# A change to a kernel

A Trainium2 kernel in raw Bass. Each change is traced through the code before it is run; then its result is given, and at the end why.

## The inputs

From the reference program:

~~~python
kernel_name = 'mk_conv_preact_d2_conv_nchw256_r2_3f93f1'
~~~

The reference program's inputs, by name, type and shape:

~~~text
x: float32 [2, 128, 32, 32]
L0_conv_Wq: float32 [8, 16, 16]
L0_conv_bq: float32 [8, 16]
L0_conv_Wk: float32 [8, 16, 16]
L0_conv_bk: float32 [8, 16]
L0_conv_Wv: float32 [8, 16, 16]
L0_conv_bv: float32 [8, 16]
L0_conv_Wp: float32 [8, 16, 16]
L0_conv_bp: float32 [8, 16]
L1_conv_conv_w: float32 [128, 1, 7, 7]
L1_conv_conv_b: float32 [128]
L1_conv_ln_g: float32 [128]
L1_conv_ln_b: float32 [128]
L1_conv_w1: float32 [128, 512]
L1_conv_b1: float32 [512]
L1_conv_w2: float32 [512, 128]
L1_conv_b2: float32 [128]
~~~

## The kernel

This version passes the check below. Parts that the changes do not touch are left out, as marked.

~~~python
from contextlib import ExitStack
import concourse.bass as bass
from concourse import mybir
F32 = mybir.dt.float32
BF16 = mybir.dt.bfloat16
F32R = mybir.dt.float32r
ACT = mybir.ActivationFunctionType
ALU = mybir.AluOpType
AX = mybir.AxisListType
P = 128
B = 2
HEADS, D = 8, 16
SIDE = 32
N = SIDE * SIDE
T = B * HEADS
NT = N // P
HALF = N // 2
PARTS = 2
TERMS = 3
STACK = TERMS * D
ROWS = STACK + PARTS
MAXIMA, VALUES = 64, 0
CELLS = 3
Q_ORDER = (0, 0, 1)
K_ORDER = (0, 1, 0)
SCALE = float(D) ** -0.5
VW = 32
PR = 4
KS = 7
PAD = KS // 2
WIDE = SIDE + 2 * PAD
PADDED = WIDE * WIDE
SHIFTS = 4
CG = P // SHIFTS
GROUPS = P // CG
SPAN = 2
TAPS = GROUPS * KS * SPAN
HID = 4 * P
FC = HID // P
PE_RUNS = (7, 10)
DVE_TAPS = (12, 14)
PE_TAPS = tuple(n // SPAN * KS + n % SPAN * SHIFTS for n in PE_RUNS)
PE_ROWS = tuple(-(-n // SPAN) for n in PE_RUNS)
POOL_TAPS = KS * KS - PE_TAPS[0] - DVE_TAPS[0]
PIECES = ((0, 0, N), (1, 0, HALF), (1, HALF, N))
OUTPUTS = PIECES[:-1] + ((1, HALF, HALF + N // 4), (1, HALF + N // 4, N))
SPLIT = tuple(max(SIDE // 2, SIDE // 2 + n - 1 - PAD) for n in PE_ROWS)
TOP = tuple(n + PAD for n in SPLIT)
GN_EPS = 1e-5
LN_EPS = 1e-6
(C_GROUP, C_WQ, C_WK) = range(0, 3 * P, P)
(V_BQ, V_BK, V_BP, V_CB, V_G, V_B, V_B2, V_B1) = range(3 * P, 3 * P + 8)
C_SOON = V_B1 + FC
(C_WV, C_WP, C_ID, C_CENTRE, C_MEAN, C_ONES, C_MASK) = range(C_SOON, C_SOON + 7 * P, P)
C_TAPS = C_MASK + CG
C_CONV = C_TAPS + TAPS
C_END = C_CONV + KS * KS
SUMS_INSIDE = 2 * (2 * KS - 2)
AHEAD = 2 * NT - 3
LATER = 2
UT_AT = 128
GN_AT = 384
TURN_AT = 4
BANKS = (4, 5, 7)
FINISH = {(HEADS, 6): ("oc", 0), (HEADS + 1, 0): ("oc", 1), (HEADS + 1, 2): ("proj", 0), (HEADS + 1, 6): ("proj", 1),
          (T - 2, 4): ("mean",), (T - 2, 6): ("var",)}
def uses_of_banks():
    uses = []
    for n in range(T * NT):
        t, j = divmod(n, NT)
        uses += [("half", n, c) for c in range(2)]
        if j == TURN_AT:
            uses.append(("turn", t))
        if (t, j) in FINISH:
            uses.append(FINISH[t, j])
    return uses
def cell_of(t):
    return t % CELLS * N
def build(nc, x, wpack, bvrow, ones3, w1, w2, out):
    pad_dram = nc.dram_tensor("pad_dram", (P, PADDED + SHIFTS), F32, kind="Internal").ap()
# ... lines 81 to 83 left out
    with ExitStack() as ctx:
        def sb(name, shape, dt=F32):
            return ctx.enter_context(nc.sbuf_tensor(name, shape, dt))
        def sem(name):
            return ctx.enter_context(nc.semaphore(name))
        xs = sb("xs", [P, B, N])
        xn = sb("xn", [P, B, N])
        w = sb("w", [P, C_END])
        bv = sb("bv", [P, 1])
        bout = sb("bout", [P, 1])
        hl = sb("hl", [P, B, 2, PARTS, N], F32R)
# ... lines 95 to 99 left out
        va = sb("va", [P, T * NT * VW])
# ... lines 101 to 130 left out
        ps = ctx.enter_context(nc.psum_tensor("ps", [P, 8, HALF], F32))
        sm = [ps[:, 2 * i:2 * i + 2, :].rearrange("p a n -> p (a n)") for i in range(2)]
        st = [ps[:, b, :] for b in (4, 5)]
        pv = ps[:, 6, :]
        mi = ps[:, 7, :]
        def bank(*use):
            return ps[:, bank_of[use], :]
        def mt_of(s):
            return (bank("turn", s - 1) if s else mi)[0:PARTS * NT, 0:P]
        def ut_of(t):
            return (bank("turn", t + 1) if t + 1 < T else mi)[:, UT_AT:UT_AT + 2 * P]
        def otp_of(t):
            return (us[:, t % 2, :] if t < T - 2 else ut_of(t)).rearrange("p (k q v) -> p q k v", q=4, v=VW)
        halves = [hl[:, b, :, :, :].rearrange("p i r n -> p (i r n)").bitcast(F32) for b in range(B)]
        spare = halves[1]
# ... lines 146 to 154 left out
        lower = ps[:, 4:6, :].rearrange("p a n -> p (a n)")
        upper = ps[:, 6:8, :].rearrange("p a n -> p (a n)")
        projected = [sm, [upper, lower]]
        conv_out = sm[0]
        centred = sm[1]
        mlp_out = lower
        lnb = mi[:, GN_AT + 4 * B + 1:GN_AT + 4 * B + 1 + FC]
        def var_out(k):
            return sm[0][:, 0:quarter(k)] if k == 0 else pv[:, P * k:P * k + quarter(k)]
        def scale_out(k):
            return sm[0] if k == 0 else mi
        def quarter(k):
            return (PIECES[k][2] - PIECES[k][1]) // 4
        def tiles(k):
            return (PIECES[k][2] - PIECES[k][1]) // P
        def var_turned(k):
            return sm[0][:, HALF:HALF + NT] if k == 0 else pv[:, 3 * P + NT * k:3 * P + NT * k + tiles(k)]
# ... lines 172 to 175 left out
        ones = w[:, C_ONES:C_ONES + P]
        def vec(c, n=1):
            return w[:, c:c + n]
        def image(tile):
            return tile.rearrange("p (a c) -> p a c", c=SIDE)
        def window(k, tap):
            _, lo, hi = PIECES[k]
            dy, dx = tap // KS, tap % KS
            return xpad[:, 0:PADDED].rearrange("p (a c) -> p a c", c=WIDE)[
                :, lo // SIDE + dy:hi // SIDE + dy, dx:dx + SIDE]
        def weight(tap):
            return w[:, C_CONV + tap:C_CONV + tap + 1]
        made = {}
        def S(name, b=None):
            full = name if b is None else f"{name}_{b}"
            if full not in made:
                made[full] = sem(full)
            return made[full]
# ... lines 194 to 197 left out
        mt_done = sem("mt_done")
# ... lines 199 to 208 left out
        def gn_out(n, k):
            where = bank(("mean", "var")[k]) if n == B else mi
            return where[:, GN_AT + 2 * n + k:GN_AT + 2 * n + k + 1]
        def gn_half(v, n, c, source, *arrived):
            v.wait_ge(*arrived)
            nc.vector.bn_stats(gn_tiles[n][0][:, 6 * c:6 * c + 6],
                               source[:, c * HALF:(c + 1) * HALF]).then_inc(S("gn_stats"), 1)
        def gn_aggregate(v, n):
            v.wait_ge(S("gn_stats"), 2 * n + 2)
            nc.vector.bn_aggr(gn_tiles[n][1][:, :], gn_tiles[n][0][:, :]).then_inc(S("gn_chan"), 1)
        def gn_spread(v, n):
            _, chan, dev, spread, _, _, mean = gn_tiles[n]
            v.wait_ge(S("gn_mean"), n + 1)
            v.wait_ge(S("gn_chan"), n + 1)
            nc.vector.tensor_copy(mean[:, :], gn_out(n, 0)).then_inc(S("gn_mean2"), 1)
            v.wait_ge(S("gn_mean2"), n + 1)
            nc.vector.tensor_tensor(dev[:, :], chan[:, 0:1], mean[:, :], ALU.subtract).then_inc(S("gn_dev"), 1)
            v.wait_ge(S("gn_dev"), n + 1)
            nc.vector.scalar_tensor_tensor(out=spread[:, :], in0=dev[:, :], scalar=dev[:, 0:1], in1=chan[:, 1:2],
                                           op0=ALU.mult, op1=ALU.add).then_inc(S("gn_spread"), 1)
        def gn_vareps(v, n):
            v.wait_ge(S("gn_var"), n + 1)
            nc.vector.tensor_scalar(gn_tiles[n][4][:, :], gn_out(n, 1), GN_EPS, None, ALU.add)\
                .then_inc(S("gn_ve"), 1)
        def gn_shift(v, n):
            rs, mean = gn_tiles[n][5:7]
            v.wait_ge(S("gn_rstd"), n + 1)
            nc.vector.tensor_scalar(nshift[:, n - B:n - B + 1], mean[:, 0:1], rs[:, 0:1], -1.0, ALU.mult, ALU.mult)\
                .then_inc(S("gn_shift"), 1)
        def gn_apply(v, n, source, dest, done):
            rs, mean = gn_tiles[n][5:7]
            v.wait_ge(S("gn_rstd"), n + 1)
            nc.vector.tensor_scalar(dest, source, mean[:, 0:1], rs[:, 0:1],
                                    ALU.subtract, ALU.mult).then_inc(done, 1)
        def gn_pe_mean(t, n):
            t.wait_ge(S("gn_chan"), n + 1)
            nc.tensor.matmul(gn_out(n, 0), group, gn_tiles[n][1][:, 0:1], start=True, stop=True)\
                .then_inc(S("gn_mean"), 1)
        def gn_pe_var(t, n):
            t.wait_ge(S("gn_spread"), n + 1)
            nc.tensor.matmul(gn_out(n, 1), group, gn_tiles[n][3][:, :], start=True, stop=True)\
                .then_inc(S("gn_var"), 1)
        def gn_pool(g, n):
            ve, rs = gn_tiles[n][4:6]
            g.wait_ge(S("gn_ve"), n + 1)
            nc.gpsimd.tensor_tensor(rs[:, :], ve[:, :], power[:, 0:1], ALU.pow).then_inc(S("gn_rstd"), 1)
        def stack(queue, i, t, n, blocks=range(TERMS)):
            order, dst = ((Q_ORDER, qs), (K_ORDER, ks))[i]
            queue.wait_ge(S(f"part{i}{n}", t // HEADS), 2 - t // HEADS)
            h = t % HEADS
            for g in blocks:
                if order[g] == n:
                    queue.dma_start(
                        dst[MAXIMA + g * D:MAXIMA + (g + 1) * D, cell_of(t):cell_of(t) + N].bitcast(F32),
                        hl[h * D:(h + 1) * D, t // HEADS, i, n, :].bitcast(F32)).then_inc(S("stack", t), 16)
        def whole_stack(queue, t):
            for n in range(PARTS):
                for i in range(2):
                    stack(queue, i, t, n)
        def second_stack(queue, t):
            queue.wait_ge(S("stack", t), 16 * 2 * TERMS)
            cols = slice(cell_of(t), cell_of(t) + N)
            for side in (qs, ks):
                queue.dma_start(side[VALUES:VALUES + STACK, cols].bitcast(F32),
                                side[MAXIMA:MAXIMA + STACK, cols].bitcast(F32)).then_inc(S("second", t), 16)
        inner = xpad[:, 0:PADDED].rearrange("p (a c) -> p a c", c=WIDE)[:, PAD:PAD + SIDE, PAD:PAD + SIDE]
        def x1_rows(b, lo, hi):
            return (image(x1[:, 0, :]) if b == 0 else inner)[:, lo // SIDE:hi // SIDE, :]
        def ends(b, h):
            return ((0, TOP[b] * WIDE), (TOP[b] * WIDE, (SIDE + PE_ROWS[b] - 1) * WIDE))[h]
        def fill_directly(queue, h, shifts):
            lo, hi = ends(1, h)
            queue.wait_ge(S("xpad", 1), h + 1)
            for half in range(2):
                queue.wait_ge(S(f"conv{half}", 0), 1)
            for s in shifts:
                for g in range(GROUPS):
                    queue.dma_start(xr[s * CG:(s + 1) * CG, g, lo:hi], xpad[g * CG:(g + 1) * CG, lo + s:hi + s])\
                        .then_inc(S(f"rep{h}", 1), 16)
        @block.sync
        def _(sp):
# ... lines 290 to 292 left out
            sp.dma_start(w[:, 0:C_SOON], wpack[:, 0:C_SOON]).then_inc(S("w_soon"), 16)
            sp.dma_start(xs[:, 1, :], x[1]).then_inc(S("x_1"), 16)
            sp.dma_start(w[:, C_SOON:C_END], wpack[:, C_SOON:C_END]).then_inc(S("w"), 16)
            sp.dma_start(bv[:, :], bvrow.rearrange("a p -> p a")).then_inc(S("bv"), 16)
            sp.dma_start(w1s[:, :], w1).then_inc(S("w1"), 16)
            for n in range(PARTS):
                stack(sp, 0, 0, n)
            stack(sp, 1, 0, 0, (2,))
            stack(sp, 1, 0, 1)
            whole_stack(sp, 1)
            second_stack(sp, 0)
            sp.dma_start(w2s[:, :, :], w2.rearrange("(f p) c -> p f c", p=P)).then_inc(S("w2"), 16)
            sp.wait_ge(S("minus"), 1)
            sp.dma_start(
                ks[VALUES + STACK:VALUES + ROWS, :].bitcast(F32).rearrange("p (a n) -> p a n", n=N),
                minus[:, :].rearrange("p (a n) -> p a n", a=1).broadcast_to([PARTS, CELLS, N])).then_inc(S("kones"), 16)
            whole_stack(sp, 2)
            second_stack(sp, 1)
            def row_max(s):
                sp.wait_ge(mt_done, s + 1)
                sp.dma_start(qs[VALUES + STACK:VALUES + ROWS, cell_of(s):cell_of(s) + N].bitcast(F32)
                             .rearrange("r (i p) -> r i p", p=P),
                             mrows[:, s % 2, :].bitcast(F32)).then_inc(s_mrow[s % 2], 16)
            def next_stacks(t):
                if t + 2 < T:
                    sp.wait_ge(s_ready, NT * t)
                    whole_stack(sp, t + 2)
                if t >= 2:
                    sp.wait_ge(st_ready, 2 * NT * (t - 1))
                second_stack(sp, t + 1)
            def send_pad(b, h):
                lo, hi = ends(b, h)
                sp.wait_ge(S("xpad", b), h + 1)
                sp.dma_start(pad_dram[:, lo + h * (SHIFTS - 1):hi + SHIFTS - 1],
                             xpad[:, lo + h * (SHIFTS - 1):hi + SHIFTS - 1]).then_inc(S(f"pad_sent{h}", b), 16)
            def fill(b, h):
                lo, hi = ends(b, h)
                sp.wait_ge(S(f"pad_sent{h}", b), 16)
                for s in range(SHIFTS):
                    sp.dma_start(xr[s * CG:(s + 1) * CG, :, lo:hi],
                                 pad_dram[:, lo + s:hi + s].rearrange("(g c) n -> c g n", c=CG))\
                        .then_inc(S(f"rep{h}", b), 16)
# ... lines 335 to 353 left out
        def _(g):
            nc.gpsimd.memset(power[:, :], -0.5).then_inc(S("power"), 1)
            nc.gpsimd.memset(zeros[:, :], 0.0).then_inc(S("power"), 1)
            nc.gpsimd.memset(warm[:, :], 0.0).then_inc(S("warm"), 1)
            nc.gpsimd.memset(va[:, :], 0.0).then_inc(S("va0"), 1)
            g.wait_ge(S("va0"), 1)
            nc.gpsimd.memset(va[:, :].rearrange("p (t v) -> p t v", v=VW)[:, :, D:D + 1], 1.0).then_inc(S("va0"), 1)
            nc.gpsimd.memset(minus[:, :], -1.0).then_inc(S("minus"), 1)
            g.wait_ge(S("power"), 2)
# ... lines 363 to 365 left out
            def split_max(s):
                r = s % 2
                if s >= 2:
                    g.wait_ge(mt_ready, s - 1)
                g.wait_ge(max_done, NT * s + NT)
                high, low = (mparts[:, r, n * NT:(n + 1) * NT] for n in range(PARTS))
                nc.gpsimd.tensor_copy(high, mx[:, r, :]).then_inc(m_step, 1)
                g.wait_ge(m_step, 2 * s + 1)
                nc.gpsimd.tensor_tensor(low, mx[:, r, :], high, ALU.subtract).then_inc(m_step, 1)
            def low_part(i):
                g.wait_ge(S(f"part{i}0", 1), 1)
                g.wait_ge(S(f"copied{i}"), 1)
                nc.gpsimd.tensor_tensor(hl[:, 1, i, 1, :], hl[:, 1, i, 1, :].bitcast(F32), hl[:, 1, i, 0, :].bitcast(F32),
                                        ALU.subtract).then_inc(S(f"part{i}1", 1), 1)
            split_max(0)
            for i in range(2):
                low_part(i)
            split_max(1)
            nc.gpsimd.memset(xpad[:, :], 0.0).then_inc(S("xpad0"), 1)
            nc.gpsimd.tensor_tensor(
                wt[:, :, :], w[:, C_TAPS:C_CONV].rearrange("p (m a) -> p m a", a=1).broadcast_to([P, TAPS, CG]),
                w[:, C_MASK:C_MASK + CG].rearrange("p (a c) -> p a c", a=1).broadcast_to([P, TAPS, CG]),
                ALU.mult).then_inc(S("wt"), 1)
            g.wait_ge(S("w1"), 16)
            nc.gpsimd.tensor_scalar(w1g[:, :], w1s[:, :], vec(V_G), 0.0, ALU.mult, ALU.add).then_inc(S("w1g"), 1)
            def added(out, a, b):
                n = steps[0]
                if n:
                    g.wait_ge(S("inside"), n)
                else:
                    g.wait_ge(S("w"), 16)
                if b is None:
                    nc.gpsimd.tensor_scalar(out, a, 1.0, 0.0, ALU.mult, ALU.add).then_inc(S("inside"), 1)
                else:
                    nc.gpsimd.tensor_tensor(out, a, b, ALU.add).then_inc(S("inside"), 1)
                steps[0] += 1
            def sums_inside(line, tap, spread, middle):
                added(line(0), tap(PAD), tap(PAD + 1))
                for d in range(PAD + 2, KS):
                    added(line(0), line(0), tap(d))
                for i in range(PAD):
                    added(line(i + 1), line(i), tap(PAD - 1 - i))
                added(spread, middle, None)
                added(line(SIDE - 1), tap(0), tap(1))
                for d in range(2, PAD + 1):
                    added(line(SIDE - 1), line(SIDE - 1), tap(d))
                for i in range(PAD - 1):
                    added(line(SIDE - 2 - i), line(SIDE - 1 - i), tap(PAD + 1 + i))
            steps = [0]
            def rows_inside():
                sums_inside(lambda a: rowsums[:, a, :], lambda d: w[:, C_CONV + d * KS:C_CONV + (d + 1) * KS],
                            rowsums[:, PAD + 1:SIDE - PAD, :],
                            rowsums[:, PAD:PAD + 1, :].broadcast_to([P, SIDE - 2 * PAD - 1, KS]))
            def taps_inside():
                sums_inside(lambda c: image(inside)[:, :, c], lambda d: rowsums[:, :, d],
                            image(inside)[:, :, PAD + 1:SIDE - PAD],
                            image(inside)[:, :, PAD:PAD + 1].broadcast_to([P, SIDE, SIDE - 2 * PAD - 1]))
            def pad_image():
                g.wait_ge(S("xpad0"), 1)
                g.wait_ge(S("projected"), 2)
                nc.gpsimd.tensor_tensor(inner, image(xs[:, 0, :]), image(oc[:, 0, :]), ALU.add).then_inc(S("xpad", 0), 2)
                g.wait_ge(S("xpad", 0), 2)
                nc.gpsimd.tensor_copy(image(x1[:, 0, :]), inner).then_inc(S("x1", 0), 1)
# ... lines 429 to 441 left out
            def ln_pow(k):
                g.wait_ge(S("ln_ve"), k + 1)
                nc.gpsimd.tensor_tensor(rstd[:, k, 0:tiles(k)], vareps[:, k, 0:tiles(k)], power[:, 0:tiles(k)],
                                        ALU.pow).then_inc(S("ln_rstd"), 1)
# ... lines 446 to 451 left out
            pad_image()
            g.wait_ge(S("stack", HEADS - 1), 16 * 2 * TERMS)
            conv_taps(0, 2)
            split_max(T - 4)
# ... lines 456 to 468 left out
        def _(a):
# ... lines 470 to 473 left out
            def values(b):
                a.wait_ge(S("projv", b), 1)
                for c in range(2):
                    for j in range(4):
                        last = nc.scalar.activation(
                            va[:, :].rearrange("p (t j v) -> p j t v", j=NT, v=VW)
                            [:, 4 * c + j, b * HEADS:(b + 1) * HEADS, 0:D],
                            st[c][:, j * P:(j + 1) * P].rearrange("p (h d) -> p h d", d=D), ACT.Copy)
                last.then_inc(S("va", b), 1)
            def copy_max(s):
                a.wait_ge(mt_ready, s + 1)
                if s >= 2:
                    a.wait_ge(s_mrow[s % 2], 16 * (s // 2))
                nc.scalar.activation(mrows[:, s % 2, :], mt_of(s), ACT.Copy).then_inc(mt_done, 1)
            for i in range(2):
                for c in range(2):
                    a.wait_ge(S(f"proj{i}", 0), c + 1)
                    cols = slice(c * HALF, (c + 1) * HALF)
                    nc.scalar.activation(hl[:, 0, i, 0, cols], sm[i][:, cols], ACT.Identity, bias=vec(V_BQ + i))\
                        .then_inc(S(f"part{i}0", 0), 1)
            stack(nc.scalar, 1, 0, 0, (0,))
            values(0)
            for i in range(2):
                a.wait_ge(S(f"proj{i}", 1), 2)
                nc.scalar.activation(hl[:, 1, i, 0, :], projected[1][i], ACT.Identity, bias=vec(V_BQ + i))\
                    .then_inc(S(f"part{i}0", 1), 1)
                nc.scalar.activation(hl[:, 1, i, 1, :].bitcast(F32), projected[1][i], ACT.Identity, bias=vec(V_BQ + i))\
                    .then_inc(S(f"copied{i}"), 1)
            copy_max(0)
            values(1)
            def copy_u(t):
                a.wait_ge(pv_done, NT * t + NT)
                if t >= 2:
                    a.wait_ge(ot_ready, t - 1)
                nc.scalar.activation(u[:, t % 2, :], out_v, ACT.Copy).then_inc(u_ready, 1)
            def head(t, also={}):
                for j in range(NT):
                    n = NT * t + j
                    for c in range(2):
                        a.wait_ge(st_ready, 2 * n + c + 1)
                        if c == 0 and n >= PR:
                            a.wait_ge(pv_done, n - PR + 1)
                        nc.scalar.activation(pr[:, n % PR, c * HALF:(c + 1) * HALF], bank("half", n, c), ACT.Exp,
                                             scale=SCALE).then_inc(exp_done, 1)
                    if j == LATER - 1 and t:
                        copy_u(t - 1)
                    if j == TURN_AT and t + 1 < T:
                        copy_max(t + 1)
                        if t:
                            copy_turned(t - 1)
                    if j in also:
                        also[j]()
            def copy_turned(t):
                if t >= 2:
                    a.wait_ge(ot_done, t - 1)
                nc.scalar.activation(us[:, t % 2, :], ut_of(t), ACT.Copy).then_inc(us_ready, 1)
            def copy_oc(c):
                a.wait_ge(S("ot_T", 0), c + 1)
                nc.scalar.activation(oc[:, 0, c * HALF:(c + 1) * HALF], bank("oc", c), ACT.Copy).then_inc(S("oc", 0), 1)
            def copy_proj(c):
                a.wait_ge(S("bout"), 1)
                a.wait_ge(S("projp", 0), c + 1)
                nc.scalar.activation(oc[:, 0, c * HALF:(c + 1) * HALF], bank("proj", c), ACT.Identity, bias=bout[:, 0:1])\
                    .then_inc(S("projected"), 1)
            def border(b):
                rs, mean = gn_tiles[B + b][5:7]
                a.wait_ge(S("gn_shift"), b + 1)
                a.wait_ge(S("inside"), SUMS_INSIDE)
                if b:
                    a.wait_ge(S("scale"), 1)
                nc.scalar.activation(diag[:, :], inside[:, :], ACT.Identity, bias=vec(V_CB), scale=nshift[:, b:b + 1])\
                    .then_inc(S("border"), 1)
            def ln_square(k):
                b, lo, hi = PIECES[k]
                a.wait_ge(S("centred"), k + 1)
                nc.scalar.activation(sq[b][:, lo:hi], centred[:, lo:hi], ACT.Square).then_inc(S("sq"), 1)
            def ln_centred(k):
                b, lo, hi = PIECES[k]
                nc.scalar.activation(yc[b][:, lo:hi], centred[:, lo:hi], ACT.Copy).then_inc(S("yc"), 1)
# ... lines 553 to 556 left out
            def gelus(k, first=0, end=FC):
                b, lo, hi = PIECES[k]
                for f in range(first, end):
                    a.wait_ge(S("hid"), FC * k + f + 1)
                    a.wait_ge(S("b1"), 1)
                    nc.scalar.activation(hid[b][:, f, lo:hi], sm[f % 2][:, lo:hi], ACT.Gelu,
                                         bias=b1s[:, f:f + 1]).then_inc(S("gelu"), 1)
            copy_u(T - 1)
            ln_centred(0)
            a.wait_ge(S("ot_T", 1), 1)
            nc.scalar.activation(oc[:, 1, 0:HALF], lower[:, 0:HALF], ACT.Copy).then_inc(S("oc", 1), 1)
            gelus(0)
            a.wait_ge(S("rep0", 1), 16 * SHIFTS * GROUPS)
# ... lines 570 to 579 left out
        def _(v):
            def low_part(i, c):
                v.wait_ge(S(f"part{i}0", 0), c + 1)
                cols = slice(c * HALF, (c + 1) * HALF)
                nc.vector.scalar_tensor_tensor(out=hl[:, 0, i, 1, cols], in0=sm[i][:, cols], scalar=vec(V_BQ + i),
                                               in1=hl[:, 0, i, 0, cols].bitcast(F32), op0=ALU.add, op1=ALU.subtract)\
                    .then_inc(S(f"part{i}1", 0), 1)
            for c in range(2):
                gn_half(v, 0, c, xs[:, 0, :], S(f"x_half{c}"), 16)
            gn_aggregate(v, 0)
            gn_spread(v, 0)
            gn_vareps(v, 0)
            gn_apply(v, 0, xs[:, 0, :], xn[:, 0, :], S("xn", 0))
            for c in range(2):
                gn_half(v, 1, c, xs[:, 1, :], S("x_1"), 16)
            gn_aggregate(v, 1)
            v.wait_ge(S("w_soon"), 16)
            low_part(0, 0)
            gn_spread(v, 1)
            low_part(0, 1)
            low_part(1, 0)
            gn_vareps(v, 1)
            low_part(1, 1)
            gn_apply(v, 1, xs[:, 1, :], xn[:, 1, :], S("xn", 1))
            v.wait_ge(S("value_bias"), 1)
            nc.vector.tensor_tensor(bout[:, :], mi[:, GN_AT + 4 * B:GN_AT + 4 * B + 1], vec(V_BP), ALU.add)\
                .then_inc(S("bout"), 1)
            v.wait_ge(S("lnb"), 1)
            nc.vector.tensor_tensor(b1s[:, :], lnb, vec(V_B1, FC), ALU.add).then_inc(S("b1"), 1)
            def maxima(s, i):
                v.wait_ge(s_ready, NT * s + (i + 1))
                if i == 0 and s >= 2:
                    v.wait_ge(m_step, 2 * s - 2)
                nc.vector.tensor_reduce(mx[:, s % 2, i:i + 1], sm[(NT * s + i) % 2], AX.X, ALU.max).then_inc(max_done, 1)
            def normalise(t):
                r = t % 2
                if t < T - 2:
                    v.wait_ge(us_ready, t + 1)
                else:
                    v.wait_ge(ot_ready, t + 1)
                nc.vector.reciprocal(rden[:, r, :, :], otp_of(t)[:, :, :, D]).then_inc(rd_ready, 1)
                v.wait_ge(rd_ready, t + 1)
                nc.vector.tensor_tensor(
                    ot[:, :, t * D:(t + 1) * D].rearrange("p (q k) d -> p q k d", k=2),
                    otp_of(t)[:, :, :, 0:D],
                    rden[:, r, :, :].rearrange("p q (k a) -> p q k a", a=1).broadcast_to([P, 4, 2, D]), ALU.mult).then_inc(ot_done, 1)
            def head(t, also={}):
                for j in range(NT):
                    maxima(*divmod(NT * t + j + AHEAD, NT))
                    if j == TURN_AT and t:
                        normalise(t - 1)
                    if j in also:
                        also[j]()
            def conv_taps(k, lo, hi=None):
                b, first, end = PIECES[k]
                before = DVE_TAPS[b] * (k - b)
# ... lines 636 to 664 left out
            def ln_copy(k):
                v.wait_ge(S("ln_var"), k + 1)
                nc.vector.tensor_copy(variance[:, k, 0:quarter(k)], var_out(k)).then_inc(S("ln_row"), 1)
            def ln_eps(k):
                v.wait_ge(S("ln_turned"), k + 1)
                nc.vector.tensor_scalar(vareps[:, k, 0:tiles(k)], var_turned(k), LN_EPS, None, ALU.add)\
                    .then_inc(S("ln_ve"), 1)
            def ln_diag(k):
                v.wait_ge(S("ln_rstd"), k + 1)
                if k:
                    v.wait_ge(S("scale"), k)
                nc.vector.tensor_tensor(
                    diag[:, 0:tiles(k) * P].rearrange("p (i c) -> p i c", c=P),
                    ident.rearrange("p (a c) -> p a c", a=1).broadcast_to([P, tiles(k), P]),
                    rstd[:, k, 0:tiles(k)].rearrange("p (i a) -> p i a", a=1).broadcast_to([P, tiles(k), P]), ALU.mult)\
                    .then_inc(S("diag"), 1)
            def ln_apply(k):
                b, lo, hi = PIECES[k]
                v.wait_ge(S("scale"), k + 1)
                v.wait_ge(S("yc"), k + 1)
                nc.vector.tensor_tensor(yn[:, b, lo:hi], yc[b][:, lo:hi], scale_out(k)[:, 0:hi - lo], ALU.mult)\
                    .then_inc(S("yn"), 1)
            def output(k):
                for b, lo, hi in OUTPUTS[k:] if k == len(PIECES) - 1 else OUTPUTS[k:k + 1]:
                    v.wait_ge(S("mlp"), k + 1)
                    nc.vector.scalar_tensor_tensor(out=image(fin[b][:, lo:hi]), in0=image(mlp_out[:, lo:hi]),
                                                   scalar=vec(V_B2), in1=x1_rows(b, lo, hi),
                                                   op0=ALU.add, op1=ALU.add).then_inc(S("fin"), 1)
            def residual_padded(c):
                lo, hi = (0, SPLIT[1] * SIDE) if c == 0 else (SPLIT[1] * SIDE, N)
                if c == 0:
                    v.wait_ge(S("pool_tap"), POOL_TAPS)
                    v.wait_ge(S("dve_tap", 0), DVE_TAPS[0])
                    for h in range(2):
                        v.wait_ge(S(f"pad_sent{h}", 0), 16)
                    v.wait_ge(S("projp", 1), 2)
                nc.vector.scalar_tensor_tensor(out=inner[:, lo // SIDE:hi // SIDE, :], in0=image(lower[:, lo:hi]),
                                               scalar=bout[:, 0:1], in1=image(xs[:, 1, lo:hi]),
                                               op0=ALU.add, op1=ALU.add).then_inc(S("xpad", 1), 1)
# ... lines 704 to 763 left out
            output(2)
        @block.tensor
        def _(t_):
            def project(b, i, lo=0, hi=2):
                t_.wait_ge(S("xn", b), 1)
                if b:
                    t_.wait_ge(*((S("va", 0), 1) if i else (S("bout"), 1)))
                for c in range(lo, hi):
                    last = nc.tensor.matmul(projected[b][i][:, c * HALF:(c + 1) * HALF], vec(C_WQ + i * P, P),
                                            xn[:, b, c * HALF:(c + 1) * HALF], start=True, stop=True)
                    last.then_inc(S(f"proj{i}", b), 1)
            def project_v(b, lo, hi):
                t_.wait_ge(S("w"), 16)
                if b:
                    t_.wait_ge(S("copied1"), 1)
                for j in range(lo, hi):
                    o = st[j // 4][:, (j % 4) * P:(j % 4 + 1) * P]
                    last = nc.tensor.matmul(o, xn[:, b, j * P:(j + 1) * P], vec(C_WV, P), start=True, stop=True)
                if hi == NT:
                    last.then_inc(S("projv", b), 1)
            def value_bias():
                t_.wait_ge(S("bv"), 16)
                t_.wait_ge(S("w"), 16)
                t_.wait_ge(S("gn_ve"), B)
                nc.tensor.matmul(mi[:, GN_AT + 4 * B:GN_AT + 4 * B + 1], vec(C_WP, P), bv[:, :], start=True, stop=True)\
                    .then_inc(S("value_bias"), 1)
            def first_bias():
                t_.wait_ge(S("w1"), 16)
                t_.wait_ge(S("gn_ve"), B)
                for f in range(FC):
                    last = nc.tensor.matmul(lnb[:, f:f + 1], w1s[:, f * P:(f + 1) * P], vec(V_B), start=True, stop=True)
                last.then_inc(S("lnb"), 1)
            def keep_busy(n, where=pv):
                for _ in range(n):
                    nc.tensor.matmul(where, warm[:, 0:P], warm[:, :], start=True, stop=True)
            t_.wait_ge(S("warm"), 1)
            keep_busy(11)
            t_.wait_ge(S("w_soon"), 16)
            gn_pe_mean(t_, 0)
            keep_busy(2)
            gn_pe_var(t_, 0)
            keep_busy(5)
            project(0, 0)
            gn_pe_mean(t_, 1)
            project(0, 1)
            gn_pe_var(t_, 1)
            project_v(0, 0, NT)
            first_bias()
            value_bias()
            t_.wait_ge(S("b1"), 1)
            project(1, 0)
            def scores(k, c):
                s, i = divmod(k, NT)
                if c == 0:
                    if k >= 2:
                        t_.wait_ge(max_done, k - 1)
                    if i == 0:
                        t_.wait_ge(S("stack", s), 16 * 2 * TERMS)
                rows = slice(MAXIMA, MAXIMA + STACK)
                last = nc.tensor.matmul(sm[k % 2][:, c * HALF:(c + 1) * HALF],
                                        qs[rows, cell_of(s) + i * P:cell_of(s) + (i + 1) * P],
                                        ks[rows, cell_of(s) + c * HALF:cell_of(s) + (c + 1) * HALF],
                                        start=True, stop=True)
                if c == 1:
                    last.then_inc(s_ready, 1)
            def free(*use):
                if use not in previous:
                    return
                kind, *of = previous[use]
                if kind == "half":
                    n, c = of
                    t_.wait_ge(exp_done, 2 * n + c + 1)
                elif kind == "turn":
                    t_.wait_ge(mt_done, min(of[0] + 2, T))
                    if T - 1 > of[0] > 0:
                        t_.wait_ge(us_ready, of[0])
                    elif of[0]:
                        t_.wait_ge(ot_done, of[0])
                elif kind == "oc":
                    t_.wait_ge(S("oc", 0), of[0] + 1)
                elif kind == "proj":
                    t_.wait_ge(S("projected"), of[0] + 1)
                elif kind == "mean":
                    t_.wait_ge(S("gn_mean2"), B + 1)
                elif kind == "var":
                    t_.wait_ge(S("gn_ve"), B + 1)
            def turn_max(s):
                t_.wait_ge(m_step, 2 * s + 2)
                nc.tensor.transpose(mt_of(s), mparts[:, s % 2, :].bitcast(F32), ident).then_inc(mt_ready, 1)
            def turn_u(t):
                t_.wait_ge(u_ready, t + 1)
                for i in range(2):
                    last = nc.tensor.transpose(ut_of(t)[:, i * P:(i + 1) * P], u[:, t % 2, i * P:(i + 1) * P], ident)
                last.then_inc(ot_ready, 1)
            def scores_t(n, c):
                t, j = divmod(n, NT)
                free("half", n, c)
                if j == 0 and c == 0:
                    t_.wait_ge(S("second", t), 32)
                    t_.wait_ge(s_mrow[t % 2], 16 * (t // 2 + 1))
                rows = slice(VALUES, VALUES + ROWS)
                nc.tensor.matmul(bank("half", n, c), ks[rows, cell_of(t) + j * P:cell_of(t) + (j + 1) * P],
                                 qs[rows, cell_of(t) + c * HALF:cell_of(t) + (c + 1) * HALF],
                                 start=True, stop=True).then_inc(st_ready, 1)
            def times_v(n):
                t, j = divmod(n, NT)
                if j == 0 and t:
                    t_.wait_ge(u_ready, t)
                t_.wait_ge(exp_done, 2 * n + 2)
                for q in range(4):
                    last = nc.tensor.matmul(out_v[q * VW:(q + 1) * VW, :], va[:, n * VW:(n + 1) * VW],
                                            pr[:, n % PR, 2 * P * q:2 * P * (q + 1)],
                                            start=(j == 0), stop=(j == NT - 1))
                last.then_inc(pv_done, 1)
            def both_scores(n):
                for c in range(2):
                    scores_t(n, c)
                    if n + AHEAD < NT * T:
                        scores(n + AHEAD, c)
            def head(t, also=()):
                for j in range(NT):
                    n = NT * t + j
                    both_scores(n)
                    if j == TURN_AT:
                        free("turn", t)
                        if t:
                            turn_u(t - 1)
                        if t + 1 < T:
                            turn_max(t + 1)
                    if n < LATER:
                        keep_busy(2)
                    if (t, j) in FINISH:
                        finish(*FINISH[t, j])
                    if n >= LATER:
                        times_v(n - LATER)
                    for at, function, *arguments in also:
                        if at == j:
                            function(*arguments)
            def finish(kind, *of):
                free(kind, *of)
                if kind == "oc":
                    t_.wait_ge(ot_done, HEADS)
                    for i in range(NT // 2):
                        last = nc.tensor.transpose(bank("oc", *of)[:, i * P:(i + 1) * P], ot[:, of[0] * NT // 2 + i, 0:P], ident)
                    last.then_inc(S("ot_T", 0), 1)
                elif kind == "proj":
                    t_.wait_ge(S("oc", 0), of[0] + 1)
                    nc.tensor.matmul(bank("proj", *of), vec(C_WP, P), oc[:, 0, of[0] * HALF:(of[0] + 1) * HALF],
                                     start=True, stop=True).then_inc(S("projp", 0), 1)
                elif kind == "mean":
                    gn_pe_mean(t_, B)
                elif kind == "var":
                    gn_pe_var(t_, B)
            for i in range(2):
                t_.wait_ge(S(f"part{i}1", 0), 2)
            keep_busy(3, sm[0][:, 0:HALF])
            for k in range(AHEAD):
                for c in range(2):
                    scores(k, c)
                if k in (1, 3):
                    project(1, 1, k // 2, k // 2 + 1)
                if k == 2:
                    keep_busy(1, st[1])
                if k == 4:
                    t_.wait_ge(S("copied0"), 1)
                if k in (7, 9):
                    project_v(1, 2 * (k - 7), 2 * (k - 5))
                if k == 9:
                    turn_max(0)
                if k >= 4 and k not in (7, 9):
                    keep_busy(2)
            t_.wait_ge(S("kones"), 16)
            t_.wait_ge(S("va", 1), 1)
            for t in range(T - 2):
                head(t)
            def conv(b, half, lo, hi):
                if lo == 0:
                    t_.wait_ge(S(f"rep{half}", b), 16 * SHIFTS * (GROUPS if b else 1))
                    if b == 0:
                        t_.wait_ge(S("wt"), 1)
                        t_.wait_ge(max_done, NT * T - 1)
                for m in range(lo, hi):
                    dy, e = m // SPAN, m % SPAN
                    at = (dy + half * SIDE // 2) * WIDE + e * SHIFTS
                    for g in range(GROUPS):
                        rows = xr[:, g, at:at + SIDE // 2 * WIDE].rearrange("p (a c) -> p a c", c=WIDE)
                        last = nc.tensor.matmul(conv_out[g * CG:(g + 1) * CG, half * HALF:(half + 1) * HALF],
                                                wt[:, g * KS * SPAN + m, :], rows[:, :, 0:SIDE],
                                                start=(m == 0), stop=(m == PE_RUNS[b] - 1))
                if hi == PE_RUNS[b]:
                    last.then_inc(S(f"conv{half}", b), 1)
            def banks(k):
                _, lo, hi = PIECES[k]
                return [slice(c, c + HALF) for c in range(lo, hi, HALF)]
            def centre_out(k):
                b = PIECES[k][0]
                t_.wait_ge(S("y"), k + 1)
                t_.wait_ge(S("b1"), 1)
                for cols in banks(k):
                    last = nc.tensor.matmul(centred[:, cols], centre, y[b][:, cols], start=True, stop=True)
                last.then_inc(S("centred"), 1)
            def ln_var(k):
                b, lo, _ = PIECES[k]
                t_.wait_ge(S("sq"), k + 1)
                if k == 2:
                    t_.wait_ge(S("ln_ve"), 2)
                for q in range(4):
                    last = nc.tensor.matmul(var_out(k)[q * VW:(q + 1) * VW, :], w[:, C_MEAN:C_MEAN + VW],
                                            sq[b][:, lo + q * quarter(k):lo + (q + 1) * quarter(k)],
                                            start=True, stop=True)
                last.then_inc(S("ln_var"), 1)
            def ln_turn(k):
                t_.wait_ge(S("ln_row"), k + 1)
                for n in range(quarter(k) // P):
                    last = nc.tensor.matmul(var_turned(k).rearrange("p (q n) -> p q n", n=quarter(k) // P)[:, :, n],
                                            variance[:, k, n * P:(n + 1) * P], ident[:, 0:P:VW],
                                            start=True, stop=True)
                last.then_inc(S("ln_turned"), 1)
            def ln_scale(k):
                t_.wait_ge(S("diag"), k + 1)
                if k:
                    t_.wait_ge(S("yn"), k)
                for c in range(len(banks(k))):
                    last = nc.tensor.matmul(scale_out(k)[:, c * HALF:(c + 1) * HALF], ones,
                                            diag[:, c * HALF:(c + 1) * HALF], start=True, stop=True)
                last.then_inc(S("scale"), 1)
# ... lines 990 to 1071 left out
def kernel(**inputs):
# ... lines 1073 to 1075 left out
    def get(name):
        return np.ascontiguousarray(inputs[name])
    def heads_on_diagonal(m):
        full = np.zeros((P, P), m.dtype)
        for h in range(HEADS):
            full[h * D:(h + 1) * D, h * D:(h + 1) * D] = m[h].T
        return full
# ... lines 1083 to 1086 left out
    mask = np.tile(np.eye(CG, dtype=f32), (SHIFTS, 1))
# ... lines 1088 to 1109 left out
    args = [nc.dram_tensor(n, a.shape, mybir.dt.from_np(a.dtype), kind="ExternalInput").ap()
            for n, a in arrays.items()]
    out = nc.dram_tensor("out", (B, P, N), F32, kind="ExternalOutput").ap()
# ... lines 1113 to 1116 left out
~~~

## The check

Each version is built for the chip and then run in the instruction-level simulator with its race detector on. The run must end, and the outputs must be finite and agree with the reference within bounds. A version can fail by a data race, a semaphore race, a deadlock, NaN or inf, wrong values, a read of memory that it has not written, or a refusal by the build. The simulator fills memory that was never written with NaN and refuses most reads of bytes that still belong to an earlier tile.

## Change 1, to the kernel above

~~~diff
--- before.py
+++ after.py
@@ -136,7 +136,7 @@
         def bank(*use):
             return ps[:, bank_of[use], :]
         def mt_of(s):
-            return (bank("turn", s - 1) if s else mi)[0:PARTS * NT, 0:P]
+            return (bank("turn", s - 1) if s else st[0])[0:PARTS * NT, 0:P]
         def ut_of(t):
             return (bank("turn", t + 1) if t + 1 < T else mi)[:, UT_AT:UT_AT + 2 * P]
         def otp_of(t):
@@ -158,7 +158,10 @@
         conv_out = sm[0]
         centred = sm[1]
         mlp_out = lower
-        lnb = mi[:, GN_AT + 4 * B + 1:GN_AT + 4 * B + 1 + FC]
+        bias_out = pv[:, 0:1]
+        lnb = pv[:, 1:1 + FC]
+        def values_in(b, c):
+            return ps[:, (4, 6)[b] + c, :]
         def var_out(k):
             return sm[0][:, 0:quarter(k)] if k == 0 else pv[:, P * k:P * k + quarter(k)]
         def scale_out(k):
@@ -252,21 +255,25 @@
             ve, rs = gn_tiles[n][4:6]
             g.wait_ge(S("gn_ve"), n + 1)
             nc.gpsimd.tensor_tensor(rs[:, :], ve[:, :], power[:, 0:1], ALU.pow).then_inc(S("gn_rstd"), 1)
-        def stack(queue, i, t, n, blocks=range(TERMS)):
+        def stack(queue, i, t, n, blocks=range(TERMS), c=None):
             order, dst = ((Q_ORDER, qs), (K_ORDER, ks))[i]
-            queue.wait_ge(S(f"part{i}{n}", t // HEADS), 2 - t // HEADS)
+            queue.wait_ge(S(f"part{i}{n}", t // HEADS), 2 - t // HEADS if c is None else c + 1)
             h = t % HEADS
+            lo, hi = (0, N) if c is None else (c * HALF, (c + 1) * HALF)
             for g in blocks:
                 if order[g] == n:
                     queue.dma_start(
-                        dst[MAXIMA + g * D:MAXIMA + (g + 1) * D, cell_of(t):cell_of(t) + N].bitcast(F32),
-                        hl[h * D:(h + 1) * D, t // HEADS, i, n, :].bitcast(F32)).then_inc(S("stack", t), 16)
+                        dst[MAXIMA + g * D:MAXIMA + (g + 1) * D, cell_of(t) + lo:cell_of(t) + hi].bitcast(F32),
+                        hl[h * D:(h + 1) * D, t // HEADS, i, n, lo:hi].bitcast(F32))\
+                        .then_inc(S("stack", t) if c != 1 else S("stack_right"), 16)
         def whole_stack(queue, t):
             for n in range(PARTS):
                 for i in range(2):
                     stack(queue, i, t, n)
         def second_stack(queue, t):
             queue.wait_ge(S("stack", t), 16 * 2 * TERMS)
+            if t == 0:
+                queue.wait_ge(S("stack_right"), 16 * TERMS)
             cols = slice(cell_of(t), cell_of(t) + N)
             for side in (qs, ks):
                 queue.dma_start(side[VALUES:VALUES + STACK, cols].bitcast(F32),
@@ -296,9 +303,10 @@
             sp.dma_start(bv[:, :], bvrow.rearrange("a p -> p a")).then_inc(S("bv"), 16)
             sp.dma_start(w1s[:, :], w1).then_inc(S("w1"), 16)
             for n in range(PARTS):
-                stack(sp, 0, 0, n)
-            stack(sp, 1, 0, 0, (2,))
-            stack(sp, 1, 0, 1)
+                stack(sp, 1, 0, n)
+            stack(sp, 0, 0, 1, c=0)
+            for n in range(PARTS):
+                stack(sp, 0, 0, n, c=1)
             whole_stack(sp, 1)
             second_stack(sp, 0)
             sp.dma_start(w2s[:, :, :], w2.rearrange("(f p) c -> p f c", p=P)).then_inc(S("w2"), 16)
@@ -378,7 +386,7 @@
                 nc.gpsimd.tensor_tensor(hl[:, 1, i, 1, :], hl[:, 1, i, 1, :].bitcast(F32), hl[:, 1, i, 0, :].bitcast(F32),
                                         ALU.subtract).then_inc(S(f"part{i}1", 1), 1)
             split_max(0)
-            for i in range(2):
+            for i in (1, 0):
                 low_part(i)
             split_max(1)
             nc.gpsimd.memset(xpad[:, :], 0.0).then_inc(S("xpad0"), 1)
@@ -478,29 +486,32 @@
                         last = nc.scalar.activation(
                             va[:, :].rearrange("p (t j v) -> p j t v", j=NT, v=VW)
                             [:, 4 * c + j, b * HEADS:(b + 1) * HEADS, 0:D],
-                            st[c][:, j * P:(j + 1) * P].rearrange("p (h d) -> p h d", d=D), ACT.Copy)
+                            values_in(b, c)[:, j * P:(j + 1) * P].rearrange("p (h d) -> p h d", d=D), ACT.Copy)
                 last.then_inc(S("va", b), 1)
             def copy_max(s):
                 a.wait_ge(mt_ready, s + 1)
                 if s >= 2:
                     a.wait_ge(s_mrow[s % 2], 16 * (s // 2))
                 nc.scalar.activation(mrows[:, s % 2, :], mt_of(s), ACT.Copy).then_inc(mt_done, 1)
-            for i in range(2):
+            for i in (1, 0):
                 for c in range(2):
                     a.wait_ge(S(f"proj{i}", 0), c + 1)
                     cols = slice(c * HALF, (c + 1) * HALF)
                     nc.scalar.activation(hl[:, 0, i, 0, cols], sm[i][:, cols], ACT.Identity, bias=vec(V_BQ + i))\
                         .then_inc(S(f"part{i}0", 0), 1)
-            stack(nc.scalar, 1, 0, 0, (0,))
+                    if i == 0 and c == 0:
+                        stack(nc.scalar, 0, 0, 0, c=0)
             values(0)
-            for i in range(2):
+            values(1)
+            def parts(i):
                 a.wait_ge(S(f"proj{i}", 1), 2)
                 nc.scalar.activation(hl[:, 1, i, 0, :], projected[1][i], ACT.Identity, bias=vec(V_BQ + i))\
                     .then_inc(S(f"part{i}0", 1), 1)
                 nc.scalar.activation(hl[:, 1, i, 1, :].bitcast(F32), projected[1][i], ACT.Identity, bias=vec(V_BQ + i))\
                     .then_inc(S(f"copied{i}"), 1)
+            parts(1)
             copy_max(0)
-            values(1)
+            parts(0)
             def copy_u(t):
                 a.wait_ge(pv_done, NT * t + NT)
                 if t >= 2:
@@ -594,15 +605,15 @@
                 gn_half(v, 1, c, xs[:, 1, :], S("x_1"), 16)
             gn_aggregate(v, 1)
             v.wait_ge(S("w_soon"), 16)
+            low_part(1, 0)
+            low_part(1, 1)
             low_part(0, 0)
             gn_spread(v, 1)
             low_part(0, 1)
-            low_part(1, 0)
             gn_vareps(v, 1)
-            low_part(1, 1)
             gn_apply(v, 1, xs[:, 1, :], xn[:, 1, :], S("xn", 1))
             v.wait_ge(S("value_bias"), 1)
-            nc.vector.tensor_tensor(bout[:, :], mi[:, GN_AT + 4 * B:GN_AT + 4 * B + 1], vec(V_BP), ALU.add)\
+            nc.vector.tensor_tensor(bout[:, :], bias_out, vec(V_BP), ALU.add)\
                 .then_inc(S("bout"), 1)
             v.wait_ge(S("lnb"), 1)
             nc.vector.tensor_tensor(b1s[:, :], lnb, vec(V_B1, FC), ALU.add).then_inc(S("b1"), 1)
@@ -767,7 +778,7 @@
             def project(b, i, lo=0, hi=2):
                 t_.wait_ge(S("xn", b), 1)
                 if b:
-                    t_.wait_ge(*((S("va", 0), 1) if i else (S("bout"), 1)))
+                    t_.wait_ge(S("va", 1 - i), 1)
                 for c in range(lo, hi):
                     last = nc.tensor.matmul(projected[b][i][:, c * HALF:(c + 1) * HALF], vec(C_WQ + i * P, P),
                                             xn[:, b, c * HALF:(c + 1) * HALF], start=True, stop=True)
@@ -775,21 +786,21 @@
             def project_v(b, lo, hi):
                 t_.wait_ge(S("w"), 16)
                 if b:
-                    t_.wait_ge(S("copied1"), 1)
+                    t_.wait_ge(S("xn", 1), 1)
+                    t_.wait_ge(S("bout"), 1)
+                    t_.wait_ge(S("b1"), 1)
                 for j in range(lo, hi):
-                    o = st[j // 4][:, (j % 4) * P:(j % 4 + 1) * P]
+                    o = values_in(b, j // 4)[:, (j % 4) * P:(j % 4 + 1) * P]
                     last = nc.tensor.matmul(o, xn[:, b, j * P:(j + 1) * P], vec(C_WV, P), start=True, stop=True)
                 if hi == NT:
                     last.then_inc(S("projv", b), 1)
             def value_bias():
                 t_.wait_ge(S("bv"), 16)
                 t_.wait_ge(S("w"), 16)
-                t_.wait_ge(S("gn_ve"), B)
-                nc.tensor.matmul(mi[:, GN_AT + 4 * B:GN_AT + 4 * B + 1], vec(C_WP, P), bv[:, :], start=True, stop=True)\
+                nc.tensor.matmul(bias_out, vec(C_WP, P), bv[:, :], start=True, stop=True)\
                     .then_inc(S("value_bias"), 1)
             def first_bias():
                 t_.wait_ge(S("w1"), 16)
-                t_.wait_ge(S("gn_ve"), B)
                 for f in range(FC):
                     last = nc.tensor.matmul(lnb[:, f:f + 1], w1s[:, f * P:(f + 1) * P], vec(V_B), start=True, stop=True)
                 last.then_inc(S("lnb"), 1)
@@ -803,15 +814,13 @@
             keep_busy(2)
             gn_pe_var(t_, 0)
             keep_busy(5)
+            project(0, 1)
+            gn_pe_mean(t_, 1)
             project(0, 0)
-            gn_pe_mean(t_, 1)
-            project(0, 1)
+            project_v(0, 0, NT)
             gn_pe_var(t_, 1)
-            project_v(0, 0, NT)
             first_bias()
             value_bias()
-            t_.wait_ge(S("b1"), 1)
-            project(1, 0)
             def scores(k, c):
                 s, i = divmod(k, NT)
                 if c == 0:
@@ -858,6 +867,8 @@
             def scores_t(n, c):
                 t, j = divmod(n, NT)
                 free("half", n, c)
+                if n == 1 and c == 0:
+                    t_.wait_ge(S("copied0"), 1)
                 if j == 0 and c == 0:
                     t_.wait_ge(S("second", t), 32)
                     t_.wait_ge(s_mrow[t % 2], 16 * (t // 2 + 1))
@@ -890,7 +901,7 @@
                             turn_u(t - 1)
                         if t + 1 < T:
                             turn_max(t + 1)
-                    if n < LATER:
+                    if 0 < n < LATER:
                         keep_busy(2)
                     if (t, j) in FINISH:
                         finish(*FINISH[t, j])
@@ -916,24 +927,22 @@
                     gn_pe_var(t_, B)
             for i in range(2):
                 t_.wait_ge(S(f"part{i}1", 0), 2)
-            keep_busy(3, sm[0][:, 0:HALF])
             for k in range(AHEAD):
+                if k == NT // 2:
+                    t_.wait_ge(S("stack_right"), 16 * TERMS)
                 for c in range(2):
                     scores(k, c)
                 if k in (1, 3):
-                    project(1, 1, k // 2, k // 2 + 1)
-                if k == 2:
-                    keep_busy(1, st[1])
-                if k == 4:
-                    t_.wait_ge(S("copied0"), 1)
-                if k in (7, 9):
-                    project_v(1, 2 * (k - 7), 2 * (k - 5))
+                    project_v(1, 2 * (k - 1), 2 * (k + 1))
+                if k in (5, 7):
+                    project(1, 1, (k - 5) // 2, (k - 3) // 2)
                 if k == 9:
+                    t_.wait_ge(S("copied1"), 1)
                     turn_max(0)
-                if k >= 4 and k not in (7, 9):
-                    keep_busy(2)
+                if k in (9, 11):
+                    project(1, 0, (k - 9) // 2, (k - 7) // 2)
             t_.wait_ge(S("kones"), 16)
-            t_.wait_ge(S("va", 1), 1)
+            t_.wait_ge(mt_done, 1)
             for t in range(T - 2):
                 head(t)
             def conv(b, half, lo, hi):
~~~

### Trace

1. The hunks, in order.
   - mt_of(0) moves from bank 7 to bank 4.
   - The bias outputs move to bank 6 (`bias_out`, `lnb`), and `values_in` gives banks 4,5 for batch 0 and 6,7 for batch 1.
   - `stack` gains a half index c and the semaphore stack_right; `second_stack(0)` waits for it.
   - The sync queue sends K whole, then Q by halves.
   - Pool's low_part order becomes 1, 0.
   - ScalarE reorders batch 0 parts and runs values(1), parts(1), copy_max(0), parts(0).
   - VectorE reorders its low parts and reads `bias_out`.
   - PE changes the waits of `project`, `project_v`, `value_bias` and `first_bias`, its startup order, the AHEAD loop, a copied0 wait at n == 1, and its keep_busy calls.

2. Stack counts. K_ORDER (0,1,0) gives two DMAs for n=0 and one for n=1, all with c=None: 48. Q_ORDER (0,0,1) with c=0 gives two on the scalar queue (n=0) and one on sync (n=1): 48. S("stack",0) totals 96 = 16*2*TERMS. With c=1 there are 2+1 DMAs, so stack_right = 48 = 16*TERMS. Both waits ask for the full total, so no partial sum of several DMAs can satisfy them.

3. Does a half stack read hl before it is written? For c=0 the wait is part00 or part01 >= 1, and the first increment of each comes from columns 0:512 (`low_part(0, 0)` on VectorE, c=0 on ScalarE). For c=1 the wait is 2. Each source slice is lo:hi, which is exactly the half covered.

4. Do early scores read Q columns not yet landed? Scores k=0..3 read q columns k*128 to (k+1)*128, at most 512, which is the left half; K is whole. At k == 4 the wait on stack_right precedes columns 512 and up. The DMA guidance in the Trainium skill makes the full completion count the proof that data landed, and both counts are full. `second_stack(0)` copies all 1024 columns after both waits.

5. Startup on PE. `project(0, 1)` waits xn_0 and writes banks 2,3. Is bank 7 free for gn_pe_mean(1)? xn_0 follows gn_rstd 1, gn_ve 1 and the mean copy, so VectorE's reads of group 0 are over. `project(0, 0)` writes banks 0,1 and project_v(0) banks 4,5, with no earlier reader. gn_pe_var(1) waits gn_spread 2; VectorE reaches gn_spread(1) after low_part(1,0), (1,1) and (0,0), which need only proj1_0 and proj0_0, already issued by PE. No cycle.

6. Biases in bank 6. The removed gn_ve waits guarded bank 7; bank 6 has had only PE writes. Could VectorE read bank 6 while PE writes it? VectorE waits value_bias, and first_bias is issued before it. Matmuls complete in program order, so both are finished. The next PE write to bank 6 is project_v(1) at k=1, behind bout 1 and b1 1. The start flag of value_bias clears written bits, not the data in lnb, so b1s is right.

7. Batch 1 values. k=1 gives j 0..4 into bank 6, k=3 gives 4..8 into bank 7, and hi == NT increments projv_1. Bank 7's old readers are gn_spread(1) and gn_vareps(1); xn_1 comes after gn_rstd 2, which needs gn_ve 2, and the wait is `t_.wait_ge(S("xn", 1), 1)`. ScalarE reads banks 6,7 only after projv_1.

8. Batch 1 projections. k=5,7 give c=0,1 of project(1,1) into banks 4,5, behind va_0, whose increment follows ScalarE's reads there. k=9,11 give project(1,0) with (0,1),(1,2) into banks 6,7, behind va_1. `parts(1)` waits proj1_1 = 2 and `parts(0)` waits proj0_1 = 2, so ScalarE does not touch either pair while PE still fills it.

9. turn_max(0) writes bank 4 at k=9. Its last readers are parts(1); the copied1 wait covers both activations. `copy_max(0)` reads bank 4 after mt_ready 1. Does head(0) overwrite bank 4 too soon? `t_.wait_ge(mt_done, 1)` stands before it, and also covers bank 5 through copied1.

10. Bank 7 and bank 6 in head(0). The table bank_of is filled in unprinted lines; the use list and BANKS (4,5,7) point to a rotation: half(0,0) 4, half(0,1) 5, half(1,0) 7. Are banks 6,7 still being read by parts(0) then? At n=0 keep_busy is now skipped by `0 < n < LATER`, so nothing writes bank 6. At n=1, c=0 the copied0 wait precedes the first write to bank 7, and keep_busy(2) into bank 6 comes after it. times_v starts at n=2. Scores for k=13 use sm[1] only.

11. Removed va_1 wait before the heads: project(1,0) already took va_1, and va_0 was taken at k=5, so times_v reads finished values. The removed keep_busy on sm[0] and st[1] carried no data. The wait on part{i}1_0 = 2 still protects banks 0..3; VectorE's low_part waited for ScalarE's read of the same columns.

12. Deadlock over the long chain. ScalarE: values(1) needs PE k=3; parts(1) needs k=7; copy_max(0) needs turn_max(0) at k=9, which needs m_step 2 from Pool's split_max(0), which needs max_done 8 from scores 0..7. Pool's split_max(0) comes before its low parts. parts(0) needs k=11. PE k=9 needs copied1, k=9's project needs va_1, both earlier. Scores 8..12 need stack 1, sent from batch 0 parts. All satisfied.

13. Next, Pool's low_part(1) then low_part(0) need copied1, copied0; then split_max(1) gives m_step 4 for turn_max(1) at j=4 of head 0. max_done 16 needs scores 13..15, issued at n=0..2. At n=0 scores_t needs s_mrow 16, which row_max(0) supplies after mt_done 1; its call site is unprinted. At n=1 copied0 depends on ScalarE work placed before head(0) there. Old ScalarE order within part00_1 and copied0 is kept, so the Pool subtraction operands are complete.

14. VectorE and ScalarE overlap on PSUM: `low_part(1, 0)` reads bank 2 after part10_0 = 1 while ScalarE is on bank 3; low_part(0,0) reads bank 0 while ScalarE is on bank 1. No shared bank. New operands (Q slices of 512 columns, [P,1] PSUM column) are legal forms already used. One more semaphore is added; the total cannot be formed.

15. Weighing: no fault was found. The riskiest access is the write of half(1,0) into bank 7 while parts(0) may still read it, closed by `t_.wait_ge(S("copied0"), 1)` at n == 1, given the rotation of banks; next is Q's right half, closed by the stack_right wait at k == 4. The version is expected to pass.

Verdict before the run: it passes the check (chance of passing: 88 in 100).

### Result

The version passed the check. It also gave the right result on a Trainium2 chip.

## Why change 1 passed

A near version failed with a data race:

~~~text
PsumBankConflict: PSUM bank conflict (core 0): Activation READ(ps) and the earlier PE WRITE(ps) both use PSUM bank 6, partitions 0-31, and nothing orders them: the earlier instruction is PE instruction #84 and engine Activation is only synchronized with PE instructions through #76.
Prior Instruction I-2172 :  PE Matmult out=[dt.float32@ps_set+3072:[[4096, 128], [1, 512]]] in=[dt.bfloat16@warm_set:[[512, 128], [1, 512]], dt.bfloat16@warm_set:[[512, 128], [1, 128]]] start_tensor_calc=True stop_tensor_calc=True tile_size=(128, 128) tile_position=(0, 0) 
[cut]
~~~

From that version to this one:

~~~diff
--- before.py
+++ after.py
@@ -902,5 +902,5 @@
                         if t + 1 < T:
                             turn_max(t + 1)
-                    if n < LATER:
+                    if 0 < n < LATER:
                         keep_busy(2)
                     if (t, j) in FINISH:
~~~

The weakest place is bank 6. `parts(0)` on ScalarE reads `projected[1][0]`, banks 6 and 7, after `project(1, 0, ...)` at k = 9 and 11, so it may still be reading when `head(0)` starts. `keep_busy` defaults to `where=pv`, which is bank 6. With `if 0 < n < LATER` nothing writes bank 6 at n = 0. At n = 1 `t_.wait_ge(S("copied0"), 1)` comes before `keep_busy(2)`, and copied0 is raised by the last activation of `parts(0)`.

The near version has `if n < LATER`, so `keep_busy(2)` also runs at n = 0, before that wait. Its message names a PE write from `warm` operands at offset 3072, which is 6 × 512 fp32 (bank 6), and an Activation read ordered only through PE #76, while the write is #84. The reader is likely an activation in `parts(0)`; the message does not name its instruction.

The kernel before the change kept n = 0 safe because PE waited for copied0 at `k == 4`, before any head. The deciding rule is the message's: nothing may leave two engines unordered on one bank and partitions. The PSUM skill page says the same of a bank and quadrant. The passing version was also right on the chip.

The trace in hindsight. The forecast was right. Step 10 decided it: it found that `0 < n < LATER` leaves bank 6 alone at n = 0 and that the copied0 wait precedes `keep_busy(2)` at n = 1. Step 10 inferred the rotation of `bank_of` from `BANKS`, since the table is not printed, and step 13 took the call of `row_max(0)` as given. The pass settles both doubts for the simulated run. Step 15 ranked half(1,0) on bank 7 as the riskiest access; the near run shows the same window on bank 6, which step 10 had covered.

To carry over. When a wait on a PSUM reader is moved later in PE's stream, check every PE write between the old and new place of the wait, including warm-up matmuls whose result nobody reads and whose bank is a default argument.
